# Attention stage: how the Vector engine waits for the raw Q/K projection before the RoPE pair swap

A Trainium2 kernel in raw Bass, reviewed for correctness before it was run.

## The reference

~~~python
import numpy as np
import jax
import jax.numpy as jnp
def _softmax(x, axis=-1):
    return jax.nn.softmax(x, axis=axis)
def _gelu(x):
    return jax.nn.gelu(x, approximate=True)
def _silu(x):
    return jax.nn.silu(x)
def _sigmoid(x):
    return jax.nn.sigmoid(x)
def _layernorm(x, axis=-1, eps=1e-05):
    m = jnp.mean(x, axis=axis, keepdims=True)
    v = jnp.var(x, axis=axis, keepdims=True)
    return (x - m) / jnp.sqrt(v + eps)
def _scatter_add(tgt, idx, src, axis=0):
    return tgt.at[idx].add(src)
def _segment_sum(src, seg, n):
    return jax.ops.segment_sum(src, seg, n)
kernel_name = 'mk_audio_tower_d2_tok_audfeat1024_r4_d2a8c1'
def setup_inputs(seed: int=0):
    np.random.seed(seed)
    _w = jnp.asarray
    def _rec_inputs():
        import jax
        import jax.numpy as jnp
        _rk = jax.random.key(seed)
        x = -0.000125008 + 0.999885 * jax.random.normal(jax.random.fold_in(_rk, 1), (8, 750, 128), jnp.float32)
        return x
    x = _rec_inputs()
    def _L0_tok_setup():
        import jax, jax.numpy as jnp
        import numpy as np
        PT, PF = (16, 16)
        EPS = 1e-06
        key = jax.random.key(seed)
        k1, k2, k3 = jax.random.split(key, 3)
        B, T, F = (64, 1024, 128)
        E = 256
        patch_dim = PT * PF
        x = jax.random.normal(k1, (B, T, F), dtype=jnp.float32)
        W = jax.random.normal(k2, (patch_dim, E), dtype=jnp.float32) * (1.0 / np.sqrt(patch_dim))
        b = jax.random.normal(k3, (E,), dtype=jnp.float32) * 0.02
        gamma = jnp.ones((E,), dtype=jnp.float32)
        beta = jnp.zeros((E,), dtype=jnp.float32)
        return {'x': x, 'W': W, 'b': b, 'gamma': gamma, 'beta': beta}
    _L0_tok_all = _L0_tok_setup()
    _L0_tok_in = {k: v for k, v in _L0_tok_all.items() if k in ('W', 'b', 'gamma', 'beta')}
    del _L0_tok_all
    def _L0_attn_setup():
        import jax, jax.numpy as jnp
        import numpy as np
        HEADS = 16
        DIM_HEAD = 64
        B, T, C = (4, 512, 256)
        def apply_rope(x):
            d = x.shape[-1]
            seq_len = x.shape[1]
            inv_freq = 1.0 / 10000.0 ** (jnp.arange(0, d, 2, dtype=jnp.float32) / d)
            pos = jnp.arange(seq_len, dtype=jnp.float32)
            ang = pos[:, None] * inv_freq[None, :]
            sin = jnp.sin(ang)[None]
            cos = jnp.cos(ang)[None]
            x1, x2 = (x[..., 0::2], x[..., 1::2])
            rot = jnp.stack([x1 * cos - x2 * sin, x1 * sin + x2 * cos], axis=-1)
            return rot.reshape(x.shape)
        key = jax.random.key(seed)
        ks = jax.random.split(key, 6)
        inner = HEADS * DIM_HEAD
        w = 0.02
        return {'x': jax.random.normal(ks[0], (B, T, C), dtype=jnp.float32), 'Wq': jax.random.normal(ks[1], (C, inner), dtype=jnp.float32) * w, 'Wk': jax.random.normal(ks[2], (C, inner), dtype=jnp.float32) * w, 'Wv': jax.random.normal(ks[3], (C, inner), dtype=jnp.float32) * w, 'Wo': jax.random.normal(ks[4], (inner, C), dtype=jnp.float32) * w, 'bo': jnp.zeros((C,), dtype=jnp.float32)}
    _L0_attn_all = _L0_attn_setup()
    _L0_attn_in = {k: v for k, v in _L0_attn_all.items() if k in ('Wq', 'Wk', 'Wv', 'Wo', 'bo')}
    del _L0_attn_all
    def _L0_ffn_setup():
        import jax, jax.numpy as jnp
        import numpy as np
        B, S, D, F, E, K = (4, 512, 256, 1024, 4, 2)
        key = jax.random.key(seed)
        k = jax.random.split(key, 6)
        x = jax.random.normal(k[0], (B, S, D), jnp.float32)
        router_w = jax.random.normal(k[1], (D, E), jnp.float32) * D ** (-0.5)
        router_b = jnp.zeros((E,), jnp.float32)
        w1 = jax.random.normal(k[2], (E, D, F), jnp.float32) * 0.02
        w3 = jax.random.normal(k[3], (E, D, F), jnp.float32) * 0.02
        w2 = jax.random.normal(k[4], (E, F, D), jnp.float32) * 0.02
        return {'x': x, 'router_w': router_w, 'router_b': router_b, 'w1': w1, 'w3': w3, 'w2': w2}
    _L0_ffn_all = _L0_ffn_setup()
    _L0_ffn_in = {k: v for k, v in _L0_ffn_all.items() if k in ('router_w', 'router_b', 'w1', 'w3', 'w2')}
    del _L0_ffn_all
    def _L1_attn_setup():
        import jax, jax.numpy as jnp
        import numpy as np
        B, L, D = (2, 2048, 256)
        key = jax.random.key(seed)
        ks = jax.random.split(key, 6)
        x = jax.random.normal(ks[0], (B, L, D), dtype=jnp.float32)
        mag = jnp.abs(jax.random.normal(ks[1], (D,), dtype=jnp.float32))
        ang = (2.0 * np.pi * jnp.arange(D) / D).astype(jnp.float32)
        phazor_real = mag * jnp.cos(ang)
        phazor_imag = mag * jnp.sin(ang)
        phazor_init_real = jax.random.normal(ks[2], (D,), dtype=jnp.float32)
        phazor_init_imag = jax.random.normal(ks[3], (D,), dtype=jnp.float32)
        last_conv_real = jax.random.normal(ks[4], (D,), dtype=jnp.float32)
        last_conv_imag = jax.random.normal(ks[5], (D,), dtype=jnp.float32)
        return {'x': x, 'phazor_real': phazor_real, 'phazor_imag': phazor_imag, 'phazor_init_real': phazor_init_real, 'phazor_init_imag': phazor_init_imag, 'last_conv_real': last_conv_real, 'last_conv_imag': last_conv_imag}
    _L1_attn_all = _L1_attn_setup()
    _L1_attn_in = {k: v for k, v in _L1_attn_all.items() if k in ('phazor_real', 'phazor_imag', 'phazor_init_real', 'phazor_init_imag', 'last_conv_real', 'last_conv_imag')}
    del _L1_attn_all
    def _L1_ffn_setup():
        import jax, jax.numpy as jnp
        import numpy as np
        BLOCK = 32
        W_BITS = 4
        ACT_BITS = 16
        def act_qdq(x):
            qmax = 2.0 ** (ACT_BITS - 1) - 1.0
            scale = jnp.maximum(jnp.max(jnp.abs(x)) / qmax, 1e-12)
            return jnp.clip(jnp.round(x / scale), -qmax - 1.0, qmax) * scale
        def fixed_qdq_u16(x):
            scale = 1.0 / 65536.0
            return jnp.clip(jnp.round(x / scale), 0.0, 65535.0) * scale
        def lpbq_dequant(w):
            O, I = w.shape
            qmax = 2.0 ** (W_BITS - 1) - 1.0
            wb = w.reshape(O, I // BLOCK, BLOCK)
            s = jnp.maximum(jnp.max(jnp.abs(wb), axis=-1, keepdims=True) / qmax, 1e-12)
            wq = jnp.clip(jnp.round(wb / s), -qmax - 1.0, qmax) * s
            return wq.reshape(O, I)
        key = jax.random.key(seed)
        k1, k2, k3, k4 = jax.random.split(key, 4)
        B, S, H, I = (2, 1024, 256, 768)
        x = jax.random.normal(k1, (B, S, H), jnp.float32)
        w_gate = jax.random.normal(k2, (I, H), jnp.float32) * 0.02
        w_up = jax.random.normal(k3, (I, H), jnp.float32) * 0.02
        w_down = jax.random.normal(k4, (H, I), jnp.float32) * 0.02
        return {'x': x, 'w_gate': w_gate, 'w_up': w_up, 'w_down': w_down}
    _L1_ffn_all = _L1_ffn_setup()
    _L1_ffn_in = {k: v for k, v in _L1_ffn_all.items() if k in ('w_gate', 'w_up', 'w_down')}
    del _L1_ffn_all
    return {'x': x, 'L0_tok_W': _L0_tok_in['W'], 'L0_tok_b': _L0_tok_in['b'], 'L0_tok_gamma': _L0_tok_in['gamma'], 'L0_tok_beta': _L0_tok_in['beta'], 'L0_attn_Wq': _L0_attn_in['Wq'], 'L0_attn_Wk': _L0_attn_in['Wk'], 'L0_attn_Wv': _L0_attn_in['Wv'], 'L0_attn_Wo': _L0_attn_in['Wo'], 'L0_attn_bo': _L0_attn_in['bo'], 'L0_ffn_router_w': _L0_ffn_in['router_w'], 'L0_ffn_router_b': _L0_ffn_in['router_b'], 'L0_ffn_w1': _L0_ffn_in['w1'], 'L0_ffn_w3': _L0_ffn_in['w3'], 'L0_ffn_w2': _L0_ffn_in['w2'], 'L1_attn_phazor_real': _L1_attn_in['phazor_real'], 'L1_attn_phazor_imag': _L1_attn_in['phazor_imag'], 'L1_attn_phazor_init_real': _L1_attn_in['phazor_init_real'], 'L1_attn_phazor_init_imag': _L1_attn_in['phazor_init_imag'], 'L1_attn_last_conv_real': _L1_attn_in['last_conv_real'], 'L1_attn_last_conv_imag': _L1_attn_in['last_conv_imag'], 'L1_ffn_w_gate': _L1_ffn_in['w_gate'], 'L1_ffn_w_up': _L1_ffn_in['w_up'], 'L1_ffn_w_down': _L1_ffn_in['w_down']}
def reference(x, L0_tok_W, L0_tok_b, L0_tok_gamma, L0_tok_beta, L0_attn_Wq, L0_attn_Wk, L0_attn_Wv, L0_attn_Wo, L0_attn_bo, L0_ffn_router_w, L0_ffn_router_b, L0_ffn_w1, L0_ffn_w3, L0_ffn_w2, L1_attn_phazor_real, L1_attn_phazor_imag, L1_attn_phazor_init_real, L1_attn_phazor_init_imag, L1_attn_last_conv_real, L1_attn_last_conv_imag, L1_ffn_w_gate, L1_ffn_w_up, L1_ffn_w_down):
    import jax
    import jax.numpy as jnp
    def _L0_tok_ref(x, W, b, gamma, beta):
        import jax, jax.numpy as jnp
        import numpy as np
        PT, PF = (16, 16)
        EPS = 1e-06
        B, T, F = x.shape
        pad_f = -F % PF
        pad_t = -T % PT
        if pad_f or pad_t:
            x = jnp.pad(x, ((0, 0), (0, pad_t), (0, pad_f)))
            T, F = (T + pad_t, F + pad_f)
        nt, nf = (T // PT, F // PF)
        p = x.reshape(B, nt, PT, nf, PF).transpose(0, 1, 3, 2, 4).reshape(B, nt * nf, PT * PF)
        y = jnp.einsum('bpd,de->bpe', p, W) + b
        mu = jnp.mean(y, axis=-1, keepdims=True)
        var = jnp.mean(jnp.square(y - mu), axis=-1, keepdims=True)
        y = (y - mu) * jax.lax.rsqrt(var + EPS) * gamma + beta
        return y
    def _L0_attn_ref(x, Wq, Wk, Wv, Wo, bo):
        import jax, jax.numpy as jnp
        import numpy as np
        HEADS = 16
        DIM_HEAD = 64
        B, T, C = (4, 512, 256)
        def apply_rope(x):
            d = x.shape[-1]
            seq_len = x.shape[1]
            inv_freq = 1.0 / 10000.0 ** (jnp.arange(0, d, 2, dtype=jnp.float32) / d)
            pos = jnp.arange(seq_len, dtype=jnp.float32)
            ang = pos[:, None] * inv_freq[None, :]
            sin = jnp.sin(ang)[None]
            cos = jnp.cos(ang)[None]
            x1, x2 = (x[..., 0::2], x[..., 1::2])
            rot = jnp.stack([x1 * cos - x2 * sin, x1 * sin + x2 * cos], axis=-1)
            return rot.reshape(x.shape)
        b, t, c = x.shape
        h, d = (HEADS, DIM_HEAD)
        scale = d ** (-0.5)
        def split_heads(z):
            return z.reshape(b, t, h, d).transpose(0, 2, 1, 3).reshape(b * h, t, d)
        q = split_heads(x @ Wq)
        k = split_heads(x @ Wk)
        v = split_heads(x @ Wv)
        q = apply_rope(q)
        k = apply_rope(k)
        sim = jnp.einsum('bid,bjd->bij', q, k) * scale
        causal = jnp.tril(jnp.ones((t, t), dtype=bool))
        sim = jnp.where(causal[None], sim, -jnp.inf)
        attn = jax.nn.softmax(sim, axis=-1)
        out = jnp.einsum('bij,bjd->bid', attn, v)
        out = out.reshape(b, h, t, d).transpose(0, 2, 1, 3).reshape(b, t, h * d)
        return out @ Wo + bo
    def _L0_ffn_ref(x, router_w, router_b, w1, w3, w2):
        import jax, jax.numpy as jnp
        import numpy as np
        B, S, D, F, E, K = (4, 512, 256, 1024, 4, 2)
        b, s, d = x.shape
        T = b * s
        e = router_w.shape[1]
        xf = x.reshape(T, d)
        logits = xf @ router_w + router_b
        probs = jax.nn.softmax(logits, axis=-1)
        top_p, top_i = jax.lax.top_k(probs, K)
        top_p = top_p / jnp.sum(top_p, axis=-1, keepdims=True)
        gates = jnp.zeros((T, e), xf.dtype).at[jnp.arange(T)[:, None], top_i].add(top_p)
        h = jax.nn.silu(jnp.einsum('td,edf->etf', xf, w1)) * jnp.einsum('td,edf->etf', xf, w3)
        expert_out = jnp.einsum('etf,efd->etd', h, w2)
        out = jnp.einsum('te,etd->td', gates, expert_out)
        return out.reshape(b, s, d)
    def _L1_attn_ref(x, phazor_real, phazor_imag, phazor_init_real, phazor_init_imag, last_conv_real, last_conv_imag):
        import jax, jax.numpy as jnp
        import numpy as np
        B, L, D = (2, 2048, 256)
        b, length, dim = x.shape
        dtype = x.dtype
        ph = jnp.exp(-(phazor_real * phazor_real + phazor_imag * phazor_imag)) * jnp.exp(1j * jnp.arctan2(phazor_imag, phazor_real))
        prog = jnp.power(ph[None, :], jnp.arange(length)[:, None])
        pinit = phazor_init_real + 1j * phazor_init_imag
        filt = prog * pinit[None, :]
        filt_fft = jnp.fft.fft(filt, n=2 * length, axis=0)
        x_fft = jnp.fft.fft(x.astype(jnp.complex64), n=2 * length, axis=1)
        conv = jnp.fft.ifft(filt_fft[None, :, :] * x_fft, axis=1)[:, :length, :]
        last = (last_conv_real + 1j * last_conv_imag)[None, None, :]
        conv_with_past = conv + last * prog[None, :, :] * ph[None, None, :]
        return conv_with_past.real.astype(dtype)
    def _L1_ffn_ref(x, w_gate, w_up, w_down):
        import jax, jax.numpy as jnp
        import numpy as np
        BLOCK = 32
        W_BITS = 4
        ACT_BITS = 16
        def act_qdq(x):
            qmax = 2.0 ** (ACT_BITS - 1) - 1.0
            scale = jnp.maximum(jnp.max(jnp.abs(x)) / qmax, 1e-12)
            return jnp.clip(jnp.round(x / scale), -qmax - 1.0, qmax) * scale
        def fixed_qdq_u16(x):
            scale = 1.0 / 65536.0
            return jnp.clip(jnp.round(x / scale), 0.0, 65535.0) * scale
        def lpbq_dequant(w):
            O, I = w.shape
            qmax = 2.0 ** (W_BITS - 1) - 1.0
            wb = w.reshape(O, I // BLOCK, BLOCK)
            s = jnp.maximum(jnp.max(jnp.abs(wb), axis=-1, keepdims=True) / qmax, 1e-12)
            wq = jnp.clip(jnp.round(wb / s), -qmax - 1.0, qmax) * s
            return wq.reshape(O, I)
        x = act_qdq(x)
        up = act_qdq(x @ lpbq_dequant(w_up).T)
        gate = act_qdq(x @ lpbq_dequant(w_gate).T)
        sig = fixed_qdq_u16(jax.nn.sigmoid(gate))
        gate = act_qdq(gate * sig)
        o = act_qdq(gate * up)
        return o @ lpbq_dequant(w_down).T
    h = _L0_tok_ref(x, L0_tok_W, L0_tok_b, L0_tok_gamma, L0_tok_beta)
    h = h + _L0_attn_ref(_layernorm(h, axis=-1), L0_attn_Wq, L0_attn_Wk, L0_attn_Wv, L0_attn_Wo, L0_attn_bo)
    h = h + _L0_ffn_ref(_layernorm(h, axis=-1), L0_ffn_router_w, L0_ffn_router_b, L0_ffn_w1, L0_ffn_w3, L0_ffn_w2)
    h = h + _L1_attn_ref(_layernorm(h, axis=-1), L1_attn_phazor_real, L1_attn_phazor_imag, L1_attn_phazor_init_real, L1_attn_phazor_init_imag, L1_attn_last_conv_real, L1_attn_last_conv_imag)
    h = h + _L1_ffn_ref(_layernorm(h, axis=-1), L1_ffn_w_gate, L1_ffn_w_up, L1_ffn_w_down)
    return h
_drawn_inputs = setup_inputs
def setup_inputs(seed=0):
    import zlib
    import numpy as np
    out = dict(_drawn_inputs(seed))
    spreads = {'L0_tok_gamma': (1.0, 0.2),
     'L0_tok_beta': (0.0, 0.1),
     'L0_attn_bo': (0.0, 0.1),
     'L0_ffn_router_b': (0.0, 0.8)}
    factors = {'L0_tok_b': 3.627,
     'L0_attn_Wq': 8.0,
     'L0_attn_Wk': 8.0,
     'L0_ffn_router_w': 2.756,
     'L1_ffn_w_gate': 6.161,
     'L1_ffn_w_up': 6.038,
     'L1_ffn_w_down': 6.089}
    for name, (base, spread) in spreads.items():
        noise = np.random.default_rng([zlib.crc32(name.encode()), seed]).standard_normal(out[name].shape)
        drawn = base * np.exp(spread * noise) if base else spread * noise
        out[name] = jnp.asarray(drawn.astype(out[name].dtype))
    for name, factor in factors.items():
        out[name] = (out[name] * factor).astype(out[name].dtype)
    return out
~~~

## The kernel before

This version passed the check below.

Parts that the change does not touch are left out, as marked.

~~~python
from contextlib import ExitStack
import numpy as np
import concourse.bass as bass
from concourse import mybir
from concourse.alu_op_type import AluOpType as ALU
F32 = mybir.dt.float32
F32R = mybir.dt.float32r
BF16 = mybir.dt.bfloat16
ACT = mybir.ActivationFunctionType
AX_X = mybir.AxisListType.X
AX_XY = mybir.AxisListType.XY
P = 128
BATCH = 8
TIME, FREQ = 750, 128
PATCH = 16
TOK = -(-TIME // PATCH) * (FREQ // PATCH)
TOKENS = BATCH * TOK
DIM = 256
HALVES = DIM // P
HEADS, HEAD = 16, 64
INNER = HEADS * HEAD
PAIRS = HEADS // 2
EXPERTS, FFN = 4, 1024
QFFN, QBLOCK = 768, 32
TILES = -(-TOK // P)
TILE_ROWS = [min(P, TOK - P * i) for i in range(TILES)]
BANK = 512
NEG = -1e30
VECTORS = ("L0_tok_b", "L0_tok_gamma", "L0_tok_beta", "L0_attn_bo", "L1_attn_phazor_real",
           "L1_attn_phazor_imag", "L1_attn_phazor_init_real", "L1_attn_phazor_init_imag",
           "L1_attn_last_conv_real", "L1_attn_last_conv_imag")
EPS_TOK, EPS_LN, PLUS_MAGIC, MINUS_MAGIC = range(4)
def scopes(nc):
    ctx = ExitStack()
    sb = lambda name, shape, dt=F32: ctx.enter_context(nc.sbuf_tensor(name, shape, dt))
    sem = lambda name: ctx.enter_context(nc.semaphore(name))
# ... lines 37 to 96 left out
                with pe.Fori(0, BATCH // 2) as i:
                    for u in range(2):
                        pe.wait_ge(centered, 2 * i + u + 1)
                        for c in range(HALVES):
                            last = pe.matmul(psum[:, u, 0:TOK], ones[:], src[:, c, tokens_of(2 * i + u)],
                                             start=(c == 0), stop=(c == HALVES - 1))
                        last.then_inc(mean_made, 1)
                    for u in range(2):
                        pe.wait_ge(std_made, 2 * i + u + 1)
                        pe.wait_ge(squared, 2 * i + u + 1)
                        for c in range(HALVES):
                            last = pe.matmul(psum[:, 2 + u, 0:TOK], ones[:], square[:, u, c, :],
                                             start=(c == 0), stop=(c == HALVES - 1))
                        last.then_inc(var_made, 1)
            @block.vector
            def _(dve):
                dve.sem_inc(centered, 2)
                dve.sem_inc(rstd_made, 2)
                with dve.Fori(0, BATCH // 2) as i:
                    for u in range(2):
                        dve.wait_ge(mean_made, 2 * i + u + 1)
                        t = tokens_of(2 * i + u)
                        dve.tensor_tensor(dst[:, :, t], src[:, :, t],
                                          psum[:, u:u + 1, 0:TOK].broadcast_to((P, HALVES, TOK)),
                                          ALU.subtract).then_inc(centered, 1)
                    for u in range(2):
                        dve.wait_ge(std_made, 2 * i + u + 3)
                        dve.reciprocal(rstd[:, u, :], std[:, u, :]).then_inc(rstd_made, 1)
                        dve.wait_ge(rstd_made, 2 * i + u + 3)
                        t = tokens_of(2 * i + u)
                        dve.tensor_tensor(dst[:, :, t], dst[:, :, t],
                                          rstd[:, u:u + 1, :].broadcast_to((P, HALVES, TOK)),
                                          ALU.mult).then_inc(normed, 1)
            @block.scalar
            def _(act):
                act.sem_inc(std_made, 2)
                with act.Fori(0, BATCH // 2) as i:
                    for u in range(2):
                        act.wait_ge(centered, 2 * i + u + 3)
                        act.wait_ge(var_made, 2 * i + u + 1)
                        act.activation(square[:, u, :, :], dst[:, :, tokens_of(2 * i + u)],
                                       ACT.Square).then_inc(squared, 1)
                    for u in range(2):
                        act.wait_ge(var_made, 2 * i + u + 3)
                        act.wait_ge(rstd_made, 2 * i + u + 1)
                        act.activation(std[:, u, :], psum[:, 2 + u, 0:TOK], ACT.Sqrt,
                                       bias=consts[:, eps:eps + 1]).then_inc(std_made, 1)
                if affine is not None:
                    gamma, beta = affine
                    with act.Fori(0, BATCH) as n:
                        act.wait_ge(normed, n + 1)
                        for c in range(HALVES):
                            act.activation(dst[:, c, tokens_of(n)], dst[:, c, tokens_of(n)], ACT.Identity,
                                           scale=gamma[:, c:c + 1], bias=beta[:, c:c + 1])
def split_weights(nc, name, jobs, waits=()):
    ctx, sb, sem = scopes(nc)
    with ctx:
        stage = [sb(f"{name}_stage{i}", [P, *jobs[i][0].shape[1:]]) for i in range(len(jobs))]
        arrived = [sem(f"{name}_arrived{i}") for i in range(len(jobs))]
        high_made, low_made = sem(f"{name}_high"), sem(f"{name}_low")
        with nc.Block() as block:
            @block.sync
            def _(sp):
                for i, (src, _, _) in enumerate(jobs):
                    sp.dma_start(stage[i][:], src).then_inc(arrived[i], 16)
            @block.scalar
            def _(act):
                for i, (_, high, _) in enumerate(jobs):
                    act.wait_ge(arrived[i], 16)
                    act.activation(high, stage[i][:], ACT.Copy).then_inc(high_made, 1)
            @block.vector
            def _(dve):
                for i, (_, high, low) in enumerate(jobs):
                    dve.wait_ge(high_made, i + 1)
                    dve.tensor_tensor(low, stage[i][:], high.bitcast(F32), ALU.subtract).then_inc(low_made, 1)
def attention(nc, psum, norm, hid_dram, a, consts, ident, bo):
    ctx, sb, sem = scopes(nc)
    with ctx:
        wq, wk, wv = ([sb(f"{n}_{part}", [P, 2, INNER], F32R) for part in ("high", "low")]
                      for n in ("wq", "wk", "wv"))
        wo = [sb(f"wo_{part}", [P, PAIRS, DIM], F32R) for part in ("high", "low")]
        rows = lambda d: d.rearrange("(c p) n -> p c n", p=P)
        split_weights(nc, "attn_w", [(rows(a["L0_attn_Wq"]), wq[0][:], wq[1][:]),
                                     (rows(a["L0_attn_Wk"]), wk[0][:], wk[1][:]),
                                     (rows(a["L0_attn_Wv"]), wv[0][:], wv[1][:]),
                                     (rows(a["L0_attn_Wo"]), wo[0][:], wo[1][:])])
        x = [sb(f"x_{part}", [P, 2, TOK], F32R) for part in ("high", "low")]
        v = [sb(f"v_{part}", [P, TILES, INNER], F32R) for part in ("high", "low")]
        qk = [sb(f"qk_{part}", [P, 2, 2, TOK], F32R) for part in ("high", "low")]
        raw = sb("raw", [P, 2, TOK])
        swapped = sb("swapped", [P, 2, TOK])
        cosined = sb("cosined", [P, 2, TOK])
        rotated = sb("rotated", [P, 2, TOK])
        cos = sb("rope_cos", [P, 2, TOK])
        sin = sb("rope_sin", [P, 2, TOK])
        neg_max = sb("neg_max", [P, 2, 4])
        row_sum = sb("row_sum", [P, 2, 4])
        inv_sum = sb("inv_sum", [P, 2, 4])
        probs = sb("probs", [P, 2, TILES, TOK])
        pt = [sb(f"pt_{part}", [P, 2, 2, TOK], F32R) for part in ("high", "low")]
        o = [sb(f"o_{part}", [P, PAIRS, TOK], F32R) for part in ("high", "low")]
        resid = sb("resid", [P, HALVES, TOK])
        mask = sb("mask", [P, P], BF16)
        ident_b = sb("ident_b", [P, P], BF16)
        mask_f = sb("mask_f", [P, P])
        (tables_in, masks_made, resid_in, cleared, x_high, x_low, v_made, v_high, v_low, proj_made,
         raw_made, swap_made, rope_made, rot_made, qk_high, qk_ready, scores_made, max_made, exp_made,
         inv_made, probs_ready, turned, pt_high, pt_ready, mixed, o_high, o_ready, out_made, out_kept) = (
            sem(n) for n in
            "tables_in masks_made resid_in cleared x_high x_low v_made v_high v_low proj_made "
            "raw_made swap_made rope_made rot_made qk_high qk_ready scores_made max_made exp_made "
            "inv_made probs_ready turned pt_high pt_ready mixed o_high o_ready out_made out_kept".split())
        CR_ROT, CR_SCORES, CR_EXP, CR_TURN, CR_PT, CR_MIX, CR_O, CR_OUT = 2, 4, 2, 2, 1, 2, 1, 1
        BANK_PROJ, BANK_O, BANK_PT = 7, 6, 4
        three = ((0, 0), (0, 1), (1, 0))
        swap = [i ^ 1 for i in range(32)]
        def score_bank(par, it):
            if it == 2:
                return psum[0:TILE_ROWS[2], 2 * par + 1, 0:TOK]
            return psum[:, 2 * par, P * it:P * it + P * (it + 1)]
        def probs_t(j):
            return (0, 0, TOK) if j == 0 else (1, 0, TOK - P) if j == 1 else (1, TOK - P, TOK - 2 * P)
        with nc.Block() as block:
            @block.sync
            def _(sp):
                sp.dma_start(cos[:], a["c_cos"]).then_inc(tables_in, 16)
                sp.dma_start(sin[:], a["c_sin"]).then_inc(tables_in, 16)
                sp.dma_start(mask_f[:], a["c_mask"]).then_inc(tables_in, 16)
                with sp.Fori(0, BATCH) as b:
                    sp.wait_ge(out_kept, b + CR_OUT)
                    sp.dma_start(resid[:], hid_dram[:, :, tokens_of(b)]).then_inc(resid_in, 16)
            @block.tensor
            def _(pe):
                pe.sem_inc(scores_made, CR_SCORES)
                pe.sem_inc(turned, CR_TURN)
                pe.sem_inc(mixed, CR_MIX)
                pe.wait_ge(masks_made, 2)
                pe.wait_ge(cleared, 3)
                def project(b, c, k):
                    n = 2 * c + k
                    if n:
                        pe.wait_ge(raw_made, 16 * b + n)
                    w = (wq, wk)[k]
                    for i, (hw, hx) in enumerate(three):
                        for half in range(2):
                            last = pe.matmul(psum[:, BANK_PROJ, 0:TOK], w[hw][:, half, P * c:P * (c + 1)],
                                             x[hx][:, half, :], start=(i == half == 0), stop=(i == 2 and half == 1))
                    last.then_inc(proj_made, 1)
                def scores(b, h):
                    c, par = h // 2, h % 2
                    r = slice(HEAD * par, HEAD * (par + 1))
                    pe.wait_ge(qk_ready, 16 * b + 2 * c + 2)
                    pe.wait_ge(exp_made, 16 * b + h + 1)
                    for it in range(TILES):
                        ni, dst = TILE_ROWS[it], score_bank(par, it)
                        nj = P * it + ni
                        for i, (hq, hk) in enumerate(three):
                            pe.matmul(dst, qk[hq][r, c % 2, 0, P * it:P * it + ni], qk[hk][r, c % 2, 1, 0:nj],
                                      start=(i == 0), stop=False)
                        last = pe.matmul(dst[:, P * it:nj], ident_b[:, 0:ni], mask[:, 0:ni],
                                         start=False, stop=True)
                    last.then_inc(scores_made, 1)
                def turn(b, h):
                    pe.wait_ge(probs_ready, 16 * b + h + 1)
                    pe.wait_ge(pt_ready, 16 * b + h + CR_PT)
                    for j in range(TILES):
                        bank, col, _ = probs_t(j)
                        for it in range(j, TILES):
                            ni, nj = TILE_ROWS[it], TILE_ROWS[j]
                            at = col + P * (it - j)
                            last = pe.transpose(psum[0:nj, BANK_PT + bank, at:at + ni],
                                                probs[0:ni, h % 2, it, P * j:P * j + nj], ident[0:ni, 0:ni])
                    last.then_inc(turned, 1)
                def mix(b, h):
                    c = h // 2
                    pe.wait_ge(pt_ready, 16 * b + h + 1 + CR_PT)
                    pe.wait_ge(o_ready, 16 * b + h + CR_O)
                    for j in range(TILES):
                        bank, col, n = probs_t(j)
                        for i, (hv, hp) in enumerate(three):
                            nj = TILE_ROWS[j]
                            last = pe.matmul(psum[:, BANK_O, P * j:TOK], v[hv][0:nj, j, P * c:P * (c + 1)],
                                             pt[hp][0:nj, h % 2, bank, col:col + n],
                                             start=(i == j == 0), stop=(i == 2 and j == TILES - 1))
                    last.then_inc(mixed, 1)
                with pe.Fori(0, BATCH) as b:
                    pe.wait_ge(x_low, b + 1)
                    pe.wait_ge(exp_made, 16 * b + CR_EXP)
                    pe.wait_ge(pt_ready, 16 * b + CR_PT)
                    pe.wait_ge(out_kept, b + CR_OUT)
                    for t in range(TILES):
                        for half in range(2):
                            for i, (hw, hx) in enumerate(three):
                                for c in range(2):
                                    last = pe.matmul(psum[0:TILE_ROWS[t], 2 * t + half, :],
                                                     x[hx][:, c, P * t:P * t + TILE_ROWS[t]],
                                                     wv[hw][:, c, BANK * half:BANK * (half + 1)],
                                                     start=(i == c == 0), stop=(i == 2 and c == 1))
                            last.then_inc(v_made, 1)
                    project(b, 0, 0)
                    project(b, 0, 1)
                    pe.wait_ge(v_low, 6 * b + 6)
                    scores(b, 0)
                    for h in range(HEADS):
                        if h // 2 + 1 < PAIRS:
                            project(b, h // 2 + 1, h % 2)
                        if h % 2 == 0:
                            scores(b, h + 1)
                            turn(b, h)
                            if h:
                                mix(b, h - 1)
                        else:
                            turn(b, h)
                            mix(b, h - 1)
                            if h + 1 < HEADS:
                                scores(b, h + 1)
                    mix(b, HEADS - 1)
                    pe.wait_ge(o_ready, 16 * b + HEADS + CR_O)
                    for m in range(HALVES):
                        for i, (hw, ho) in enumerate(three):
                            for c in range(PAIRS):
                                last = pe.matmul(psum[:, BANK_O + m, 0:TOK], wo[hw][:, c, P * m:P * (m + 1)],
                                                 o[ho][:, c, :], start=(i == c == 0),
                                                 stop=(i == 2 and c == PAIRS - 1))
                    last.then_inc(out_made, 1)
            @block.scalar
            def _(act):
                act.sem_inc(exp_made, CR_EXP)
                def raw_copy(b, n):
                    act.wait_ge(proj_made, 16 * b + n + 1)
                    act.wait_ge(rot_made, 16 * b + n + 1)
                    act.activation(raw[:, n % 2, :], psum[:, BANK_PROJ, 0:TOK], ACT.Copy).then_inc(raw_made, 1)
                def qk_split(b, n):
                    c = n // 2
                    act.wait_ge(rot_made, 16 * b + n + 1 + CR_ROT)
                    act.wait_ge(scores_made, 16 * b + 2 * c + CR_SCORES - 2)
                    act.activation(qk[0][:, c % 2, n % 2, :], rotated[:, n % 2, :], ACT.Copy).then_inc(qk_high, 1)
                def exps(b, h):
                    act.wait_ge(max_made, 16 * b + h + 1)
                    act.wait_ge(turned, 16 * b + h + 1)
                    for it in range(TILES):
                        ni = TILE_ROWS[it]
                        last = act.activation(probs[0:ni, h % 2, it, 0:P * it + ni], score_bank(h % 2, it),
                                              ACT.Exp, bias=neg_max[0:ni, h % 2, it:it + 1],
                                              accum_out=row_sum[0:ni, h % 2, it:it + 1])
                    last.then_inc(exp_made, 1)
                def turned_high(b, h):
                    act.wait_ge(turned, 16 * b + h + 1 + CR_TURN)
                    act.wait_ge(mixed, 16 * b + h + 1)
                    act.activation(pt[0][:, h % 2, :, :], psum[:, BANK_PT:BANK_PT + 2, 0:TOK],
                                   ACT.Copy).then_inc(pt_high, 1)
                def out_high(b, h):
                    r = slice(HEAD * (h % 2), HEAD * (h % 2 + 1))
                    act.wait_ge(mixed, 16 * b + h + 1 + CR_MIX)
                    act.activation(o[0][r, h // 2, :], psum[r, BANK_O, 0:TOK], ACT.Copy).then_inc(o_high, 1)
                act.wait_ge(cleared, 3)
                with act.Fori(0, BATCH) as b:
                    act.wait_ge(scores_made, 16 * b + CR_SCORES)
                    act.activation(x[0][:], norm[:, :, tokens_of(b)], ACT.Copy).then_inc(x_high, 1)
                    for t in range(TILES):
                        for half in range(2):
                            act.wait_ge(v_made, 6 * b + 2 * t + half + 1)
                            act.activation(v[0][0:TILE_ROWS[t], t, BANK * half:BANK * (half + 1)],
                                           psum[0:TILE_ROWS[t], 2 * t + half, :], ACT.Copy).then_inc(v_high, 1)
                    for n in range(2):
                        raw_copy(b, n)
                    for n in range(2):
                        qk_split(b, n)
                    for h in range(HEADS):
                        if h // 2 + 1 < PAIRS:
                            raw_copy(b, h + 2)
                        exps(b, h)
                        if h:
                            turned_high(b, h - 1)
                        if h // 2 + 1 < PAIRS:
                            qk_split(b, h + 2)
                        if h > 1:
                            out_high(b, h - 2)
                    turned_high(b, HEADS - 1)
                    for h in range(HEADS - 2, HEADS):
                        out_high(b, h)
            @block.gpsimd
            def _(pool):
                pool.sem_inc(rot_made, CR_ROT)
                pool.wait_ge(tables_in, 48)
                with pool.Fori(0, BATCH) as b:
                    for n in range(2 * PAIRS):
                        k = n % 2
                        pool.wait_ge(raw_made, 16 * b + n + 1)
                        pool.tensor_tensor(cosined[:, k, :], raw[:, k, :], cos[:, k, :],
                                           ALU.mult).then_inc(rope_made, 1)
                        pool.wait_ge(swap_made, 16 * b + n + 1)
                        pool.tensor_tensor(swapped[:, k, :], swapped[:, k, :], sin[:, k, :],
                                           ALU.mult).then_inc(rope_made, 1)
                        pool.wait_ge(rope_made, 32 * b + 2 * n + 2)
                        pool.tensor_tensor(rotated[:, k, :], cosined[:, k, :], swapped[:, k, :],
                                           ALU.add).then_inc(rot_made, 1)
                        pool.wait_ge(qk_high, 16 * b + n + 1)
                        c = n // 2
                        pool.tensor_tensor(qk[1][:, c % 2, k, :], rotated[:, k, :],
                                           qk[0][:, c % 2, k, :].bitcast(F32), ALU.subtract).then_inc(qk_ready, 1)
            @block.vector
            def _(dve):
                dve.sem_inc(pt_ready, CR_PT)
                dve.sem_inc(o_ready, CR_O)
                dve.sem_inc(out_kept, CR_OUT)
                dve.memset(row_sum[:], 1.0).then_inc(cleared, 1)
                dve.memset(psum[:, BANK_PT:BANK_PT + 2, 0:TOK], 0.0).then_inc(cleared, 1)
                dve.memset(neg_max[:], 0.0).then_inc(cleared, 1)
                dve.wait_ge(tables_in, 48)
                dve.tensor_copy(mask[:], mask_f[:]).then_inc(masks_made, 1)
                dve.tensor_copy(ident_b[:], ident[:]).then_inc(masks_made, 1)
                def swap_pairs(b, n):
                    dve.wait_ge(raw_made, 16 * b + n + 1)
                    dve.wait_ge(masks_made, 2)
                    dve.stream_shuffle(swapped[:, n % 2, :], raw[:, n % 2, :], swap).then_inc(swap_made, 1)
                def maxima(b, h):
                    dve.wait_ge(scores_made, 16 * b + h + 1 + CR_SCORES)
                    for it in range(TILES):
                        ni = TILE_ROWS[it]
                        last = dve.tensor_reduce(neg_max[0:ni, h % 2, it:it + 1], score_bank(h % 2, it),
                                                 AX_X, ALU.max, negate=True)
                    last.then_inc(max_made, 1)
                def scale_probs(b, h):
                    dve.wait_ge(exp_made, 16 * b + h + 1 + CR_EXP)
                    dve.reciprocal(inv_sum[:, h % 2, 0:TILES], row_sum[:, h % 2, 0:TILES]).then_inc(inv_made, 1)
                    dve.wait_ge(inv_made, 16 * b + h + 1)
                    for it in range(TILES):
                        ni = TILE_ROWS[it]
                        pr = probs[0:ni, h % 2, it, 0:P * it + ni]
                        last = dve.tensor_scalar(pr, pr, inv_sum[0:ni, h % 2, it:it + 1], None, ALU.mult)
                    last.then_inc(probs_ready, 1)
                def turned_low(b, h):
                    dve.wait_ge(pt_high, 16 * b + h + 1)
                    dve.tensor_tensor(pt[1][:, h % 2, :, :], psum[:, BANK_PT:BANK_PT + 2, 0:TOK],
                                      pt[0][:, h % 2, :, :].bitcast(F32), ALU.subtract).then_inc(pt_ready, 1)
                def out_low(b, h):
                    r = slice(HEAD * (h % 2), HEAD * (h % 2 + 1))
                    dve.wait_ge(o_high, 16 * b + h + 1)
                    dve.tensor_tensor(o[1][r, h // 2, :], psum[r, BANK_O, 0:TOK],
                                      o[0][r, h // 2, :].bitcast(F32), ALU.subtract).then_inc(o_ready, 1)
                with dve.Fori(0, BATCH) as b:
                    dve.wait_ge(x_high, b + 1)
                    dve.tensor_tensor(x[1][:], norm[:, :, tokens_of(b)], x[0][:].bitcast(F32),
                                      ALU.subtract).then_inc(x_low, 1)
                    for t in range(TILES):
                        for half in range(2):
                            dve.wait_ge(v_high, 6 * b + 2 * t + half + 1)
                            cols = slice(BANK * half, BANK * (half + 1))
                            dve.tensor_tensor(v[1][0:TILE_ROWS[t], t, cols],
                                              psum[0:TILE_ROWS[t], 2 * t + half, :],
                                              v[0][0:TILE_ROWS[t], t, cols].bitcast(F32),
                                              ALU.subtract).then_inc(v_low, 1)
                    for n in range(2):
                        swap_pairs(b, n)
                    for h in range(HEADS):
                        maxima(b, h)
                        if h // 2 + 1 < PAIRS:
                            swap_pairs(b, h + 2)
                        scale_probs(b, h)
                        if h:
                            turned_low(b, h - 1)
                        if h > 1:
                            out_low(b, h - 2)
                    turned_low(b, HEADS - 1)
                    for h in range(HEADS - 2, HEADS):
                        out_low(b, h)
                    dve.wait_ge(out_made, b + 1)
                    dve.wait_ge(resid_in, 16 * b + 16)
                    for m in range(HALVES):
                        last = dve.scalar_tensor_tensor(norm[:, m, tokens_of(b)], psum[:, BANK_O + m, 0:TOK],
                                                        bo[:, m:m + 1], resid[:, m, :], ALU.add, ALU.add)
                    last.then_inc(out_kept, 1)
def spill(nc, name, src, dst):
    with nc.semaphore(f"{name}_spilled") as spilled, nc.Block() as block:
        @block.sync
        def _(sp):
            sp.dma_start(dst, src[:]).then_inc(spilled, 16)
            sp.wait_ge(spilled, 16)
def route(nc, psum, norm, gates_t, a, ident):
    ctx, sb, sem = scopes(nc)
    with ctx:
        tiles = BATCH * TILES
        w = sb("router_w", [P, 2, EXPERTS])
        bias = sb("router_b", [P, EXPERTS])
        odds = sb("odds", [P, tiles, EXPERTS])
        top = sb("odds_top", [P, tiles])
        beats = sb("beats", [P, tiles, EXPERTS])
        rank = sb("rank", [P, tiles, EXPERTS])
        total = sb("odds_total", [P, tiles])
        params, cleared, logits_made, shifted, exp_made, step, gates_made, turned, kept = (
            sem(f"route_{n}") for n in ("params", "cleared", "logits_made", "shifted", "exp_made", "step",
                                        "gates_made", "turned", "kept"))
        logits = psum[:, 0, 0:tiles * EXPERTS].rearrange("p (t e) -> p t e", e=EXPERTS)
        wide = lambda x: x[:].rearrange("p (t o) -> p t o", o=1).broadcast_to((P, tiles, EXPERTS))
        with nc.Block() as block:
            @block.sync
            def _(sp):
                sp.dma_start(w[:], a["L0_ffn_router_w"].rearrange("(c p) e -> p c e", p=P)).then_inc(params, 16)
                sp.dma_start(bias[:], a["router_b"]).then_inc(params, 16)
            @block.tensor
            def _(pe):
                pe.wait_ge(params, 32)
                pe.wait_ge(cleared, 1)
                for t in range(tiles):
                    n, at = TILE_ROWS[t % TILES], TOK * (t // TILES) + P * (t % TILES)
                    for c in range(2):
                        last = pe.matmul(logits[0:n, t, :], norm[:, c, at:at + n], w[:, c, :],
                                         start=(c == 0), stop=(c == 1))
                last.then_inc(logits_made, 1)
                pe.wait_ge(gates_made, 1)
                for t in range(tiles):
                    n = TILE_ROWS[t % TILES]
                    last = pe.transpose(psum[0:EXPERTS, t // TILES, P * (t % TILES):P * (t % TILES) + n],
                                        odds[0:n, t, :], ident[0:n, 0:n])
                    if t % TILES == TILES - 1:
                        last.then_inc(turned, 1)
            @block.scalar
            def _(act):
                act.wait_ge(shifted, 1)
# ... lines 517 to 548 left out
def split_norm(nc, norm, x):
    with nc.semaphore("norm_high") as high_made, nc.semaphore("norm_low") as low_made, nc.Block() as block:
# ... lines 551 to 560 left out
EXPERT_COLS = 2 * 2 * FFN + FFN // P * DIM
SLICE = EXPERT_COLS // BATCH
def experts(nc, psum, hid, x, gates_t, a):
    ctx, sb, sem = scopes(nc)
    with ctx:
# ... lines 566 to 575 left out
        BANK_OUT, BANK_GATE = 4, 7
# ... lines 577 to 776 left out
STEPS_TO_NORM = 17
# ... lines 778 to 823 left out
MAGIC = 1.5 * 2.0 ** 23
ACT_MAX = 32767.0
WEIGHT_MAX = 7.0
SIG_STEPS = 65536.0
TINY = 1e-12
QCHUNKS = QFFN // P
QCOLS = QFFN * DIM // P
RMAX = bass.bass_isa.ReduceOp.max
# ... lines 832 to 927 left out
def quantised_ffn(nc, psum, norm, hid, a, consts, up_gate, down, out):
    ctx, sb, sem = scopes(nc)
    up_dram = nc.dram_tensor("up_spill", [P, QCHUNKS, TOKENS], F32, kind="Internal").ap()
    three = ((0, 0), (0, 1), (1, 0))
    with ctx:
# ... lines 933 to 938 left out
        X_, UP_, GATE_, OUT_ = range(4)
# ... lines 940 to 942 left out
        with ExitStack() as part:
            q = part.enter_context(nc.sbuf_tensor("q_tokens", [P, 2, HALVES, TOK], F32))
            qhl = [part.enter_context(nc.sbuf_tensor(f"q_tokens_{k}", [P, 2, HALVES, TOK], F32R)) for k in ("high", "low")]
            up = part.enter_context(nc.sbuf_tensor("q_up", [P, QCHUNKS, TOK], F32))
            q_made, high_made, low_made, made, kept, up_out, peak_made = (
                part.enter_context(nc.semaphore(f"q1_{n}")) for n in
                ("q_made", "high_made", "low_made", "made", "kept", "up_out", "peak_made"))
            block = part.enter_context(nc.Block())
            BANKS = 6
# ... lines 952 to 1009 left out
        with ExitStack() as part:
            sig = part.enter_context(nc.sbuf_tensor("q_sig", [P, 2, QCHUNKS, TOK], F32))
            scaled, rounded, sig_made, sig_scaled, sig_ready, prod_made = (
                part.enter_context(nc.semaphore(f"q2_{n}")) for n in
# ... lines 1014 to 1058 left out
        with ExitStack() as part:
            up = part.enter_context(nc.sbuf_tensor("q_up2", [P, 2, QCHUNKS, TOK], F32))
            up_in = [part.enter_context(nc.semaphore(f"q3_up_in{u}")) for u in range(2)]
            act_scaled, up_scaled, up_rounded, prod_made = (
                part.enter_context(nc.semaphore(f"q3_{n}")) for n in
# ... lines 1064 to 1100 left out
        with ExitStack() as part:
            q = part.enter_context(nc.sbuf_tensor("q_prod", [P, QCHUNKS, TOK], F32))
            qhl = [part.enter_context(nc.sbuf_tensor(f"q_prod_{k}", [P, QCHUNKS, TOK], F32R)) for k in ("high", "low")]
            result = part.enter_context(nc.sbuf_tensor("result", [P, 2, HALVES, TOK], F32))
            stored = [part.enter_context(nc.semaphore(f"q4_stored{u}")) for u in range(2)]
            q_made, high_made, low_made, made, result_made = (
                part.enter_context(nc.semaphore(f"q4_{n}")) for n in
# ... lines 1108 to 1159 left out
def audio_tower(nc, a, out, stop=None, dump=None):
    with ExitStack() as ctx:
        psum = ctx.enter_context(nc.psum_tensor("psum", [P, 8, BANK], F32))
        hid_dram = nc.dram_tensor("hid_spill", [P, HALVES, TOKENS], F32, kind="Internal").ap()
        norm = ctx.enter_context(nc.sbuf_tensor("norm", [P, HALVES, TOKENS], F32))
        consts = ctx.enter_context(nc.sbuf_tensor("consts", [P, 4], F32))
        ones = ctx.enter_context(nc.sbuf_tensor("ones", [P, P], F32))
        ident = ctx.enter_context(nc.sbuf_tensor("ident", [P, P], F32))
        vectors = ctx.enter_context(nc.sbuf_tensor("vectors", [P, len(VECTORS), HALVES], F32))
        vec = {name: vectors[:, i, :] for i, name in enumerate(VECTORS)}
        ln_sems = [ctx.enter_context(nc.semaphore(f"ln_{n}")) for n in
                   ("mean_made", "centered", "squared", "var_made", "std_made", "rstd_made", "normed")]
        const_in = ctx.enter_context(nc.semaphore("const_in"))
# ... lines 1173 to 1182 left out
        with nc.sbuf_tensor("hid", [P, HALVES, TOKENS], F32) as hid:
# ... lines 1184 to 1191 left out
        with ExitStack() as moe:
            gates_t = moe.enter_context(nc.sbuf_tensor("gates_t", [EXPERTS, TOKENS], F32))
            x = [moe.enter_context(nc.sbuf_tensor(f"xm_{part}", [P, HALVES, TOKENS], F32R)) for part in ("high", "low")]
            with nc.sbuf_tensor("norm2", [P, HALVES, TOKENS], F32) as norm2:
# ... lines 1196 to 1202 left out
        with ExitStack() as rec:
            norm3 = rec.enter_context(nc.sbuf_tensor("norm3", [P, HALVES, TOKENS], F32))
            turn = rec.enter_context(nc.sbuf_tensor("turn", [P, 2, HALVES, TOK], F32))
            feed = rec.enter_context(nc.sbuf_tensor("feed", [P, 2, HALVES, TOK], F32))
            decay = rec.enter_context(nc.sbuf_tensor("decay", [P, HALVES], F32))
# ... lines 1208 to 1212 left out
        up_gate = [ctx.enter_context(nc.sbuf_tensor(f"up_gate_{part}", [P, HALVES, 2 * QFFN], F32R))
                   for part in ("high", "low")]
        down = [ctx.enter_context(nc.sbuf_tensor(f"down_{part}", [P, QCHUNKS, DIM], F32R))
                for part in ("high", "low")]
        quantised_weights(nc, psum, a, ident, up_gate, down)
        with nc.sbuf_tensor("norm4", [P, HALVES, TOKENS], F32) as norm4:
# ... lines 1219 to 1237 left out
def lay_out(inputs):
# ... lines 1239 to 1249 left out
    a["router_b"] = np.tile(np.asarray(inputs["L0_ffn_router_b"]), (P, 1))
# ... lines 1251 to 1255 left out
def kernel(**inputs):
# ... lines 1257 to 1260 left out
    args = {name: nc.dram_tensor(name, v.shape, mybir.dt.from_np(v.dtype), kind="ExternalInput").ap()
            for name, v in arrays.items()}
    out = nc.dram_tensor("out_features", (P, HALVES, TOKENS), F32, kind="ExternalOutput").ap()
# ... lines 1264 to 1267 left out
~~~

## The change

The pair swap for RoPE runs on the Vector engine as `stream_shuffle`, and must start only after the Scalar engine has copied the projection into `raw`. The change drops the second wait, on `masks_made`, which the loop meets trivially. In its place a one-column `memset` of a scratch tensor, `holder`, stands between the `raw_made` wait and the shuffle. The memset takes up the loop-dependent wait, and the shuffle follows it in the Vector queue with no wait of its own.

~~~diff
--- before.py
+++ after.py
@@ -198,8 +198,9 @@
         resid = sb("resid", [P, HALVES, TOK])
         mask = sb("mask", [P, P], BF16)
         ident_b = sb("ident_b", [P, P], BF16)
         mask_f = sb("mask_f", [P, P])
+        holder = sb("holder", [P, 1])
         (tables_in, masks_made, resid_in, cleared, x_high, x_low, v_made, v_high, v_low, proj_made,
          raw_made, swap_made, rope_made, rot_made, qk_high, qk_ready, scores_made, max_made, exp_made,
          inv_made, probs_ready, turned, pt_high, pt_ready, mixed, o_high, o_ready, out_made, out_kept) = (
             sem(n) for n in
@@ -407,9 +408,9 @@
                 dve.tensor_copy(mask[:], mask_f[:]).then_inc(masks_made, 1)
                 dve.tensor_copy(ident_b[:], ident[:]).then_inc(masks_made, 1)
                 def swap_pairs(b, n):
                     dve.wait_ge(raw_made, 16 * b + n + 1)
-                    dve.wait_ge(masks_made, 2)
+                    dve.memset(holder[:], 0.0)
                     dve.stream_shuffle(swapped[:, n % 2, :], raw[:, n % 2, :], swap).then_inc(swap_made, 1)
                 def maxima(b, h):
                     dve.wait_ge(scores_made, 16 * b + h + 1 + CR_SCORES)
                     for it in range(TILES):
~~~

## The check

The check is the build for the chip, then a run in the instruction-level simulator with its race detector on. The run must end, and the outputs must be finite and agree with the reference within bounds. The ways it can end:

A. it passes
B. a data race: two accesses to the same memory (SBUF, PSUM or DRAM) that nothing orders, a PSUM bank conflict among them
C. a semaphore race: a wait that different increments can meet, or an increment or clear that is not ordered with a wait and can change what the wait sees
D. deadlock or hang: instructions wait on each other for ever, whether the build finds the cycle, the simulator stops, or the run times out
E. NaN or inf turns up in an output or on the way
F. wrong values: finite, but they differ from the reference by more than the check allows
G. a read of memory that was never written or still holds another tile's data, or an access out of bounds
H. the build refuses the kernel: no space, an operand or instruction that the hardware rules do not allow, or a check of the builder such as low-precision accumulation
I. the chip stops the program with an error

## The review, before the run

**The new buffer `holder`.** It is [P, 1] F32, written by `dve.memset(holder[:], 0.0)` on every call of `swap_pairs`, and read by nobody. There are 16 calls per batch and 128 in all, all to the same four bytes per partition. The memset carries no `then_inc`, so what matters is whether another semaphore chain orders each write after the one before.

Program order on one engine is not taken as completion in this kernel. `scale_probs` waits on its own `inv_made` between `reciprocal` and `tensor_scalar`, and the norm waits on its own `rstd_made`. The Trainium skill's VectorE page likewise says the pipeline drain does not make a same-engine read after a write safe. Completion in issue order is relied on, since `last.then_inc(probs_ready, 1)` stands for three instructions.

- **n >= 3.** `swap_pairs(b, n)` waits for `raw_made`, hence `proj_made` n + 1. PE issues that projection after `turn(b, n - 3)`, which waits for `probs_ready` from `scale_probs(b, n - 3)`. DVE issues that after `swap_pairs(b, n - 1)`. The earlier memset is therefore complete.
- **n = 2.** `maxima(b, 0)` comes first and waits for `scores_made`. `scores(b, 0)` needs `qk_ready` 16b + 2, hence `swap_made` for n = 1. This is ordered.
- **Next batch, n = 0.** It lies behind `x_high` and the `out_made` wait at the end of the batch, so it is ordered.
- **n = 0 to n = 1.** The second memset waits only for `raw_made` >= 16b + 2. `raw_copy(b, 1)` needs `proj_made` 16b + 2 and `rot_made` 16b + 2. With `CR_ROT` = 2 credits, the latter means rotations of earlier batches only. `project(b, 0, 1)` needs `raw_made` 16b + 1, which is ACT's first copy. Nothing in this chain passes through the first memset or its shuffle.

So two writes of `holder`, n = 0 and n = 1 in the first batch, have only the DVE queue between them. Both write zero, the pipe is in order and a 376-column shuffle lies between, so values cannot suffer. A happens-before detector that does not count program order as completion reports this pair. One that exempts write after write on one engine lets it pass. The code shown has no other unordered Vector write pair that would show such an exemption. The unsynchronised PE accumulations into one bank may be a special case.

**`raw` into the shuffle.** ACT writes `raw` and increments `raw_made`. The wait now sits before the memset, and the shuffle follows in the same queue, so the read stays behind the wait. Safe.

**`swapped` reuse.** `raw_copy` for n + 2 waits until rotation n is counted in `rot_made`. Pool's in-place multiply of `swapped` precedes that rotation. Safe.

**`masks_made`.** It is still incremented twice, and `pe.wait_ge(masks_made, 2)` still guards `mask` and `ident_b`. The shuffle uses neither, so the removed wait protected no data of its own. Counts are unchanged, so no new deadlock appears.

**PSUM.** The change touches no bank.

**Space.** Attention holds about 200.6 KB per partition (norm 24 KB, weights 65.5 KB, v 24.6 KB, o 24 KB and the rest) against about 213 KB usable. One more column fits.

**Instruction legality.** A [P, 1] F32 SBUF memset on DVE is ordinary, and a shuffle without a wait asks for less than before.

**Numerics and initialisation.** `holder` feeds nothing, and the shuffled data are the same.

Least trust: the repeated write of the single-slot `holder` in the `for n in range(2): swap_pairs(b, n)` prologue. Two slots chosen by `n % 2`, or an increment and wait on the memset, would close it.

Chances: A 0.32, B 0.57, C 0.02, D 0.02, E 0.01, F 0.01, G 0.01, H 0.03, I 0.01.

Forecast: B.

## The result

The version failed with a data race.

~~~text
RaceCondition: Single-core race (core 0)
WRITE(holder) without proper synchronization with prior op WRITE(holder) which is DVE instruction #66, but this WRITE is only synchronized with DVE instructions through #59.
Prior Instruction I-2092 : DVE Memset wait:S[raw_made]>=R[DVE_tmp_2089] out=[dt.float32@holder_set:[[1, 128], [1, 1]]] mode=Const constant=0 
Current Instruction I-2097 : DVE Memset wait:S[raw_made]>=R[DVE_tmp_2094] out=[dt.float32@holder_set:[[1, 128], [1, 1]]] mode=Const constant=0 
~~~

## The repair

A later version passed the same check. Against the failing version:

~~~diff
--- before.py
+++ after.py
@@ -193,19 +193,19 @@
         row_sum = sb("row_sum", [P, 2, 4])
         inv_sum = sb("inv_sum", [P, 2, 4])
         probs = sb("probs", [P, 2, TILES, TOK])
         pt = [sb(f"pt_{part}", [P, 2, 2, TOK], F32R) for part in ("high", "low")]
         o = [sb(f"o_{part}", [P, PAIRS, TOK], F32R) for part in ("high", "low")]
         resid = sb("resid", [P, HALVES, TOK])
         mask = sb("mask", [P, P], BF16)
         ident_b = sb("ident_b", [P, P], BF16)
         mask_f = sb("mask_f", [P, P])
-        holder = sb("holder", [P, 1])
+        holder = sb("holder", [P, 2 * PAIRS])
         (tables_in, masks_made, resid_in, cleared, x_high, x_low, v_made, v_high, v_low, proj_made,
          raw_made, swap_made, rope_made, rot_made, qk_high, qk_ready, scores_made, max_made, exp_made,
          inv_made, probs_ready, turned, pt_high, pt_ready, mixed, o_high, o_ready, out_made, out_kept) = (
             sem(n) for n in
             "tables_in masks_made resid_in cleared x_high x_low v_made v_high v_low proj_made "
             "raw_made swap_made rope_made rot_made qk_high qk_ready scores_made max_made exp_made "
             "inv_made probs_ready turned pt_high pt_ready mixed o_high o_ready out_made out_kept".split())
         CR_ROT, CR_SCORES, CR_EXP, CR_TURN, CR_PT, CR_MIX, CR_O, CR_OUT = 2, 4, 2, 2, 1, 2, 1, 1
         BANK_PROJ, BANK_O, BANK_PT = 7, 6, 4
@@ -403,19 +403,19 @@
                 dve.sem_inc(out_kept, CR_OUT)
                 dve.memset(row_sum[:], 1.0).then_inc(cleared, 1)
                 dve.memset(psum[:, BANK_PT:BANK_PT + 2, 0:TOK], 0.0).then_inc(cleared, 1)
                 dve.memset(neg_max[:], 0.0).then_inc(cleared, 1)
                 dve.wait_ge(tables_in, 48)
                 dve.tensor_copy(mask[:], mask_f[:]).then_inc(masks_made, 1)
                 dve.tensor_copy(ident_b[:], ident[:]).then_inc(masks_made, 1)
                 def swap_pairs(b, n):
                     dve.wait_ge(raw_made, 16 * b + n + 1)
-                    dve.memset(holder[:], 0.0)
+                    dve.memset(holder[:, n:n + 1], 0.0)
                     dve.stream_shuffle(swapped[:, n % 2, :], raw[:, n % 2, :], swap).then_inc(swap_made, 1)
                 def maxima(b, h):
                     dve.wait_ge(scores_made, 16 * b + h + 1 + CR_SCORES)
                     for it in range(TILES):
                         ni = TILE_ROWS[it]
                         last = dve.tensor_reduce(neg_max[0:ni, h % 2, it:it + 1], score_bank(h % 2, it),
                                                  AX_X, ALU.max, negate=True)
                     last.then_inc(max_made, 1)
                 def scale_probs(b, h):
~~~

## Which parts matter

Each of these was run through the same check:

- only the part of the repair at lines 202 to 202 (from `holder = sb("holder", [P, 1])`) of the failing version: failed with a data race, as before
- only the part of the repair at lines 412 to 412 (from `dve.memset(holder[:], 0.0)`) of the failing version: was refused by the build ("IndexError: slice (Some(1), Some(2), None) for dimension 1 is out of range [0, 1] for [128, 1] /   line 1190, in audio_tower: attention(nc, psum, norm, hid_dram, a, consts, ident, vec["L0_attn_bo"]) /   line 399, in attention: @block.vector")

## Why

**The fault.** `holder = sb("holder", [P, 1])` is one column, and `dve.memset(holder[:], 0.0)` writes all of it on each call of `swap_pairs`. In the prologue `for n in range(2): swap_pairs(b, n)` two such writes follow each other with only a shuffle between. The first memset has no `then_inc`, and the second waits only on `raw_made`, which does not depend on the first.

**Which pair the tool names.** I-2092 and I-2097 are five apart, and their wait registers, 2089 and 2094, are also five apart. That leaves room for the shuffle and the second wait's own arithmetic. Every other pair of successive calls has at least the three reductions of a `maxima` call between them, so these are n = 0 and n = 1.

A batch trip holds 185 Vector data instructions: 1 + 6 for `x` and `v`, 32 in the swaps, 48 maxima, 16 reciprocals, 48 scalings, 16 + 16 low parts and 2 residual adds. If the tool numbers executed instructions, #66 lies in the first trip, b = 0.

**Why "only through #59".**
1. The n = 1 memset waits for `raw_made` 2, the second `raw_copy` on the Scalar engine.
2. That copy waits for `proj_made` 2, so for `project(0, 0, 1)`. Its `rot_made` 2 is met by the two credits of `pool.sem_inc(rot_made, CR_ROT)`.
3. PE issued that projection after `pe.wait_ge(x_low, b + 1)` but before `pe.wait_ge(v_low, 6 * b + 6)`.

The newest Vector instruction in this chain is therefore the `x_low` subtract. After it come six `v_low` subtracts and then the n = 0 memset, seven places later, and 66 − 7 = 59. The count assumes that waits and register operations are not numbered, and it fits exactly. Program order on the Vector engine does not count as completion for this check, for a write after a write as well.

The pair is unordered by the same argument in every batch: there `rot_made` 16b + 2 covers rotations of earlier batches only.

**The version before** put a wait in this place and wrote no memory there. The shuffle output was safe because `swapped[:, n % 2, :]` gives n = 0 and n = 1 separate slots.

**The repair.** `holder` gets `2 * PAIRS` = 16 columns, and call n writes column n, so the two writes share no bytes. A column is written again only one batch later. By then DVE has passed `dve.wait_ge(out_made, b + 1)`, which PE signals after the batch's last `o_ready`, far behind every memset of that batch. The conflict is removed, not hidden.

**The parts.** Widening alone failed with a data race as before, because `holder[:]` still covers every column. Indexing alone was refused: with one column, the slice 1 to 2 that n = 1 asks for is out of range. Both lines are needed, and the repair has no others.

**Not settled.** Two columns chosen by `n % 2` should suffice: n = 2 follows `maxima(b, 0)`, whose `scores_made` lies behind `swap_made` of n = 1, and n = 3 lies behind `probs_ready` of head 0. Not run. Dropping the memset and keeping only the `raw_made` wait was not run either.

## On a chip

Harm is not to be expected: both writes store 0.0 to the same bytes and nothing reads `holder`, so either order leaves the same memory. This rests on the code; the checker alone is shown to object. The skill's VectorE page measures stale same-engine reads after writes, which this buffer never has.

## The review in hindsight

The review forecast B and named the exact pair. The deciding step was to take the calls of `swap_pairs` by n and follow the second one's wait back: `raw_copy(b, 1)` needs `proj_made` and `rot_made`, and the `CR_ROT` credits already meet the latter. "Nothing in this chain passes through the first memset or its shuffle" is what the message says in numbers.

It kept 0.32 for a pass because the checker might exempt a write after a write on one engine, which the code shown could not settle. It placed the pair "in the first batch", although its own formula 16b + 2 leaves the pair open in every batch.

It did not go on to find how far the chain does reach. The `x_low` wait ahead of the projections and the `v_low` wait behind them would have given the point the tool reports as #59.

Its claim that the next batch is ordered agrees with the repair, which reuses each column every batch and passed. Its claims for n = 2 and n >= 3 hold on the code but were not tested, since the repair gives each call of a batch its own column. Its own cure of two slots was not run.

## What to carry to other kernels

When a change adds a write to a scratch buffer inside a repeated helper, treat the buffer like any other: find the semaphore chain from each write back to the one before it, even if nobody reads the data. Same-engine program order did not satisfy this race detector for two identical memsets. Check the back-to-back prologue calls first, since credits there can meet waits that order the later calls. When separate slots are the cure, the size and the index must change together: either one alone failed here.
